# A change to a kernel

A Trainium2 kernel in raw Bass. Each change is traced through the code before it is run; then its result is given, and at the end why.

## The inputs

From the reference program:

~~~python
kernel_name = 'mk_adaln_d2_jaxref_r8_d7b011'
~~~

The reference program's inputs, by name, type and shape:

~~~text
L0_attn_x: float32 [4, 512, 256]
L0_attn_qkv_w: float32 [256, 6144]
L0_attn_qkv_b: float32 [6144]
L0_attn_out_w: float32 [2048, 256]
L0_attn_out_b: float32 [256]
L0_ffn_amp_w: float32 [256, 256]
L0_ffn_amp_b: float32 [256]
L0_ffn_ph_w: float32 [256, 256]
L0_ffn_ph_b: float32 [256]
L0_ffn_ent_w: float32 [2, 256, 1024]
L0_ffn_ent_b: float32 [2, 1024]
L0_ffn_ent_pw: float32 [2, 1024, 256]
L0_ffn_ent_pb: float32 [2, 256]
L0_ffn_path_w: float32 [2, 2, 256, 256]
L0_ffn_path_b: float32 [2, 2, 256]
L0_ffn_phase: float32 [2, 2, 256]
L0_ffn_ln3_g: float32 [2, 256]
L0_ffn_ln3_b: float32 [2, 256]
L0_ffn_ln4_g: float32 [2, 256]
L0_ffn_ln4_b: float32 [2, 256]
L0_c: float32 [4, 256]
L0_wmod: float32 [256, 1536]
L1_attn_w_qkv: float32 [768, 256]
L1_attn_b_qkv: float32 [768]
L1_attn_w_out: float32 [256, 256]
L1_attn_b_out: float32 [256]
L1_ffn_lut: float32 [16]
L1_ffn_gate_idx: int32 [688, 256]
L1_ffn_up_idx: int32 [688, 256]
L1_ffn_down_idx: int32 [256, 688]
L1_c: float32 [4, 256]
L1_wmod: float32 [256, 1536]
~~~

## The kernel

This version passes the check below. Parts that the changes do not touch are left out, as marked.

~~~python
import concourse.bass as bass
from concourse import mybir
F32 = mybir.dt.float32
F16 = mybir.dt.float16
I32 = mybir.dt.int32
ALU = mybir.AluOpType
ACT = mybir.ActivationFunctionType
AX = mybir.AxisListType
ds = bass.ds
P = 128
B, S, D = 4, 512, 256
KT = D // P
TB = S // P
NT = B * TB
H = 16
HD = 128
QKW, VW = 2 * H * HD, H * HD
LE, PWN, EW = 2, 2, 1024
EC = EW // P
INTER = 688
IC = -(-INTER // P)
LASTI = INTER - (IC - 1) * P
LUTN = 16
IDXW = 2 * KT * INTER + IC * D
EPS = 1e-5
WS = 16.0
PS = 16.0
MASKED = 1e30
VALUE_UNITS = B * H
NSTEP = B * H
CHUNK = 1024
C_QKVB = 0
C_AMPB = C_QKVB + 3 * H
C_PHB = C_AMPB + KT
C_LN = C_PHB + KT
C_B1 = C_LN + 4 * LE * KT
C_ENTB = C_B1 + 3 * KT
NCOL = C_ENTB + LE * EC
R_OUTB, R_ENTPB, R_PATHB, R_PHASE, R_LN4G, R_LN4B, R_BOUT = 0, 1, 3, 7, 11, 12, 13
NROW = 14
DCHUNK = IDXW // 4
QTILES = (3, 2, 0, 1)
SOFF = {3: 0, 2: 512, 0: 896, 1: 1024}
SW = 1280
JOFF = {0: 0, 1: 512, 2: 896, 3: 1152}
PT_UNITS = ((1,), (2, 3), (0,))
class Kit:
    def __init__(self, nc):
        self.nc = nc
        self.n = 0
    def sem(self, name):
        self.n += 1
        return self.nc.alloc_semaphore(name)
    def sb(self, name, shape, dt):
        return self.nc.alloc_sbuf_tensor(name, shape, dt)
    def at(self, name, shape, dt, offset):
        return self.nc.alloc_sbuf_tensor_at(name, shape, dt, offset=offset)
def wait_apart(e, sem, value, passed):
    e.wait_ge(sem, value)
    if not isinstance(value, int):
        e.sem_inc(passed, 1)
def split3(pe, out, pairs, **kw):
    terms = []
    for (ah, al), (bh, bl) in pairs:
        terms += [(ah, bh), (ah, bl), (al, bh)]
    for i, (a, b) in enumerate(terms):
        ins = pe.matmul(out, a, b, start=(i == 0), stop=(i == len(terms) - 1), **kw)
    return ins
def build(nc, A, upto=9):
    k = Kit(nc)
    base = nc.sbuf_base + 31 & ~31
    slab = nc.alloc_sbuf_tensor("slab", [P, (nc.sbuf_usable_end - base) // 4 - 24], F32)
    base = base
    cur = [base]
    def place(name, shape, dt, at=None):
        n = 1
        for d in shape[1:]:
            n *= d
        n *= 2 if dt == F16 else 4
        if at is None:
            at = cur[0]
            cur[0] = (at + n + 31) & ~31
        assert at + n <= nc.sbuf_usable_end, (name, at + n)
        t = k.at(name, shape, dt, at)
        return t, at, at + ((n + 31) & ~31)
    def new(name, shape, dt):
        return place(name, shape, dt)[0]
    def region(nbytes):
        at = cur[0]
        cur[0] = (at + nbytes + 31) & ~31
        return at
# ... lines 92 to 99 left out
    stats = new("stats", [P, NT, 6], F32)
# ... lines 101 to 103 left out
    rstd = new("rstd", [P, NT], F32)
# ... lines 105 to 109 left out
    BIG = region(128 * 1024)
    DEC = region(2 * IDXW * 2)
    WORK = region(21 * 1024)
    end = cur[0]
    assert end <= nc.sbuf_usable_end, end - nc.sbuf_usable_end
    def layout(start):
        p = [start]
        def f(name, shape, dt):
            t, _, p[0] = place(name, shape, dt, p[0])
            return t
        f.pos = p
        return f
# ... lines 122 to 124 left out
    WV = big0.pos[0]
    wv_hi = big0("wv_hi", [P, KT, VW], F16)
    wv_lo = big0("wv_lo", [P, KT, VW], F16)
    WO = big0.pos[0]
# ... lines 129 to 132 left out
    STAGE = big0.pos[0]
    stg = layout(STAGE)
    NSTAGE = 4
# ... lines 136 to 157 left out
    before = layout(DEC)
# ... lines 159 to 169 left out
    bank = [nc.alloc_psum_tensor(f"bank{i}", [P, 512], F32) for i in range(8)]
    gate_rows = nc.dram_tensor("gate_rows", [2 * 2 * B * KT, P], F32, kind="Internal").ap()
    SA, CA, GA, SB, CB, GB = (KT * i for i in range(6))
    s_passed = k.sem("waits_passed")
    def load_gate(sp, layer, which, sem):
        r0 = (layer * 2 + which) * B * KT
        src = gate_rows[r0:r0 + B * KT, :].rearrange("r d -> (r d)")
        return sp.dma_start(gate[:], bass.AP(tensor=src.tensor, offset=src.offset, ap=[[0, P], [1, B * D]])
                            ).then_inc(sem, 16)
    class LayerNorm:
        def __init__(self, tag, xq, tq, banks, layer, scale, shift):
            self.xq, self.tq, self.banks = xq, tq, banks
            self.layer, self.scale, self.shift = layer, scale, shift
            self.stats, self.vareps, self.rstd, self.xn, self.turned, self.tmp, self.hi, self.lo = (
                k.sem(f"{tag}_{n}") for n in ("stats", "vareps", "rstd", "xn", "turned", "modulated", "hi", "lo"))
        def free_slots(self, v):
            v.sem_inc(self.turned, 2 * KT)
            v.sem_inc(self.tmp, KT)
            v.sem_inc(self.lo, 2 * KT)
        def vector(self, v, b0):
            self.normalise(v, b0)
            self.modulate(v, b0)
        def normalise(self, v, b0):
            for sl in range(2):
                b = 2 * b0 + sl
                for t in range(TB):
                    v.bn_stats(stats[:, b * TB + t, :], x[:, b * TB + t, :]).then_inc(self.stats, 1)
                v.wait_ge(self.stats, (TB + 5) * b + TB)
                combine_stats(v, self.stats, b, (TB + 5) * b + TB, EPS).then_inc(self.vareps, 1)
            for sl in range(2):
                b = 2 * b0 + sl
                v.wait_ge(self.rstd, b + 1)
                v.wait_ge(self.turned, KT * b + KT)
                for t in range(TB):
                    v.tensor_scalar(self.xq[sl][:, t, :], x[:, b * TB + t, :], mean[:, ds(b * TB + t, 1)],
                                    rstd[:, ds(b * TB + t, 1)], ALU.subtract, ALU.mult).then_inc(self.xn, 1)
        def modulate(self, v, b0):
            for sl in range(2):
                b = 2 * b0 + sl
                for c in range(KT):
                    v.wait_ge(self.turned, 2 * KT + KT * b + c + 1)
                    v.wait_ge(self.lo, KT * b + c + 1)
                    v.tensor_scalar(self.tq[sl][:, c, :], self.banks[c][:, :],
                                    modT[:, self.layer, self.scale + c, ds(b, 1)],
                                    modT[:, self.layer, self.shift + c, ds(b, 1)], ALU.mult, ALU.add
                                    ).then_inc(self.tmp, 1)
        def gpsimd(self, g, b0):
            self.inverse(g, b0)
            self.split_lo(g, b0)
        def inverse(self, g, b0):
            for sl in range(2):
                b = 2 * b0 + sl
                g.wait_ge(self.vareps, b + 1)
                g.tensor_tensor(rstd[:, ds(b * TB, TB)], vareps[:, ds(b * TB, TB)], mhalf[:, ds(b * TB, TB)],
                                ALU.pow).then_inc(self.rstd, 1)
        def split_lo(self, g, b0):
            for sl in range(2):
                b = 2 * b0 + sl
                for c in range(KT):
                    g.wait_ge(self.hi, KT * b + c + 1)
                    g.tensor_tensor(hT_lo[:, c, ds(b * S, S)], self.tq[sl][:, c, :],
                                    hT_hi[:, c, ds(b * S, S)], ALU.subtract).then_inc(self.lo, 1)
        def scalar(self, act, b0):
            for sl in range(2):
                b = 2 * b0 + sl
                for c in range(KT):
                    act.wait_ge(self.tmp, KT + KT * b + c + 1)
                    act.activation(hT_hi[:, c, ds(b * S, S)], self.tq[sl][:, c, :], ACT.Copy).then_inc(self.hi, 1)
        def tensor(self, pe, b0):
            for sl in range(2):
                b = 2 * b0 + sl
                for c in range(KT):
                    pe.wait_ge(self.tmp, KT * b + c + 1)
                    for t in range(TB):
                        if c == 0:
                            pe.wait_ge(self.xn, b * TB + t + 1)
                        ins = pe.transpose(self.banks[c][:, t * P:(t + 1) * P],
                                           self.xq[sl][:, t, c * P:(c + 1) * P], ident[:, :])
                    ins.then_inc(self.turned, 1)
        def wait_parts(self, pe, b):
            pe.wait_ge(self.lo, 2 * KT + KT * b + KT)
    def combine_stats(v, sem, b, done, eps, negative=None):
        tiles = ds(b * TB, TB)
        even_mean, even_m2 = stats[:, tiles, 1], stats[:, tiles, 2]
        odd_mean, odd_m2 = stats[:, tiles, 4], stats[:, tiles, 5]
        dif, tot, m2, dd = (half_var[:, i, tiles] for i in range(4))
        v.tensor_tensor(dif, even_mean, odd_mean, ALU.subtract).then_inc(sem, 1)
        v.tensor_tensor(tot, even_mean, odd_mean, ALU.add).then_inc(sem, 1)
        v.scalar_tensor_tensor(m2, even_m2, D * eps, odd_m2, ALU.add, ALU.add).then_inc(sem, 1)
        v.wait_ge(sem, done + 2)
        out, half = (mean, 0.5) if negative is None else (negative, -0.5)
        v.tensor_scalar(out[:, tiles], tot, half, None, ALU.mult).then_inc(sem, 1)
        v.scalar_tensor_tensor(dd, dif, 0.25, dif, ALU.mult, ALU.mult).then_inc(sem, 1)
        v.wait_ge(sem, done + 5)
        return v.scalar_tensor_tensor(vareps[:, tiles], m2, 1.0 / D, dd, ALU.mult, ALU.add)
# ... lines 265 to 277 left out
    MOD_GROUPS = ((0, (0, 1, 2, 3)), (0, tuple(range(4, 12))), (1, (4, 5, 10, 11)), (1, (0, 1, 2, 3, 6, 7, 8, 9)))
    def chunk_view(t, c):
        if t is wo_hi or t is wo_lo:
            return t[:, c:c + H // 2, :]
        return t[:, :, c:c + CHUNK]
    def stage_view(i, t):
        if t is wo_hi or t is wo_lo:
            return stage[i % NSTAGE][:, :].rearrange("p (h n) -> p h n", h=H // 2)
        return stage[i % NSTAGE][:, :].rearrange("p (k n) -> p k n", k=KT)
    with nc.Block() as block:
# ... lines 288 to 314 left out
        def _(g):
            g.memset(ident[:], 0.0).then_inc(s_const, 1)
            for i in range(LUTN):
                g.memset(entry[:, i:i + 1], float(i)).then_inc(s_const, 1)
            g.memset(ones16[:], 1.0).then_inc(s_const, 1)
            g.memset(mhalf[:], -0.5).then_inc(s_const, 1)
            g.wait_ge(s_const, LUTN + 3)
            g.affine_select(out=ident[:], in_=ident[:], pattern=[[-1, P]], compare_op=ALU.not_equal, fill=1.0,
                            base=0, channel_multiplier=1).then_inc(s_const, 1)
            for b0 in range(B // 2):
                ln0.gpsimd(g, b0)
        def chunk_parts(e, i):
            src, c, hi, lo, sign = chunks[i]
            if e is nc.scalar:
                e.wait_ge(s_stage[i % NSTAGE], 16 * (i // NSTAGE + 1))
                e.activation(chunk_view(hi, c), stage_view(i, hi), ACT.Copy, scale=sign * WS).then_inc(s_whi, 1)
            else:
                e.wait_ge(s_whi, i + 1)
                e.scalar_tensor_tensor(chunk_view(lo, c), stage_view(i, hi), sign * WS, chunk_view(hi, c),
                                       ALU.mult, ALU.subtract).then_inc(s_wlo, 1)
        vring = bank[0:2] + bank[6:8]
        VCH = 2
        LATE = 3
        first_values = [(u // TB, u % TB) for u in range(3 * TB)]
        @block.scalar
        def _(act):
            act.preload_act_table(ACT.Exp)
            act.wait_ge(s_c, 16)
            act.activation(sig[:], cT[:], ACT.Exp, scale=-1.0).then_inc(s_sig, 1)
            chunk_parts(act, 0)
            chunk_parts(act, 1)
# ... lines 346 to 357 left out
            def modulation(i):
                layer, tiles = MOD_GROUPS[i]
                pe.wait_ge(s_wmod, 16 * (layer + 1))
                if i >= 2:
                    pe.wait_ge(s_mread, i - 1)
                for j in tiles:
                    for c in range(KT):
                        ins = pe.matmul(bank[4 + i % 2][:, j * B:(j + 1) * B], wmod[:, c, j * P:(j + 1) * P],
                                        sil[:, (layer * KT + c) * B:(layer * KT + c + 1) * B],
                                        start=(c == 0), stop=(c == KT - 1))
                ins.then_inc(s_modp, 1)
# ... lines 369 to 461 left out
            def _(sp):
                sp.dma_start(A["dbg16"].rearrange("p (a n) -> p a n", a=4)[:, 0:2, :], hT_hi[:]).then_inc(s_dbg, 16)
                sp.dma_start(A["dbg16"].rearrange("p (a n) -> p a n", a=4)[:, 2:4, :], hT_lo[:]).then_inc(s_dbg, 16)
                sp.dma_start(A["out"], x[:]).then_inc(s_dbg, 16)
                sp.dma_start(A["dbg"], gate[:]).then_inc(s_dbg, 16)
                sp.wait_ge(s_dbg, 64)
# ... lines 468 to 516 left out
    FIRST = 0
# ... lines 518 to 541 left out
    def gate_pair():
        return gate[:].rearrange("p (b d) -> p b d", b=B)
    with nc.Block() as block:
        @block.sync
        def _(sp):
            sp.dma_start(outb[:], bass.AP(tensor=A["rows"].tensor, offset=R_OUTB * D, ap=[[0, P], [1, D]])
                         ).then_inc(s_rows, 16)
            sp.wait_ge(s_rows, 16)
            for r0, n in ((R_PHASE, 4), (R_LN4G, 2)):
                sp.dma_start(rows[:, r0 - R_PHASE:r0 - R_PHASE + n, :].rearrange("p r d -> p (r d)"),
                             bass.AP(tensor=A["rows"].tensor, offset=r0 * D, ap=[[0, P], [1, n * D]])
                             ).then_inc(s_rows2, 16)
            sp.dma_start(amph[:], A["amph"]).then_inc(s_amph, 16)
            sp.wait_ge(s_vlo, VALUE_UNITS)
            sp.dma_start(entwT[0][:], A["entwT"][:, 0]).then_inc(s_ent[0], 16)
            sp.dma_start(entpw[0][:], A["entpw"][:, 0]).then_inc(s_ent[0], 16)
        @block.gpsimd
        def _(g):
# ... lines 560 to 562 left out
            g.affine_select(out=dist[:], in_=dist[:], pattern=[[-1, S]], compare_op=ALU.is_ge, fill=MASKED,
                            base=S - P, channel_multiplier=1).then_inc(s_dist, 1)
            g.tensor_scalar(slopes[:], slopes[:], WS * WS, 1.0, ALU.mult, ALU.mult).then_inc(s_dist, 1)
            g.wait_ge(s_dist, 3)
            def alibi_of(head):
                g.tensor_tensor(alibi[:], dist[:], slopes[:, ds(head, 1)].broadcast_to([P, S]), ALU.mult
                                ).then_inc(s_alibi, 1)
# ... lines 570 to 594 left out
        def _(act):
            act.preload_act_table(ACT.Exp)
            act.wait_ge(s_bcol, 3)
            def value_parts(tt, g, u):
                act.wait_ge(s_vmm, u + 1)
                return lambda bk: act.activation(v_hi[:, tt, ds(g * 512, 512)], bk[:, :], ACT.Copy
                                                 ).then_inc(s_vhi, 1)
            def q_part(n1, head):
                act.wait_ge(s_qmm, n1 + 1)
                act.activation(q_hi[:], pr[1][:, :], ACT.Identity, bias=bcol[:, ds(head, 1)]).then_inc(s_qhi, 1)
            def k_part(n1, head):
                act.wait_ge(s_kmm, n1 + 1)
                act.activation(k_hi[:], pr[0][:, :], ACT.Identity, bias=bcol[:, ds(H + head, 1)]
                               ).then_inc(s_khi, 1)
# ... lines 609 to 637 left out
        def _(v):
            v.tensor_scalar(bcol[:, 0:H], cols[:, C_QKVB:C_QKVB + H], -WS, None, ALU.mult).then_inc(s_bcol, 1)
            v.tensor_scalar(bcol[:, H:2 * H], cols[:, C_QKVB + H:C_QKVB + 2 * H], WS, None, ALU.mult
                            ).then_inc(s_bcol, 1)
            v.tensor_scalar(bcol[:, 2 * H:3 * H], cols[:, C_QKVB + 2 * H:C_QKVB + 3 * H], WS * PS, None,
                            ALU.mult).then_inc(s_bcol, 1)
            v.wait_ge(s_bcol, 3)
            def value_lo(tt, g, u, bk):
                v.wait_ge(s_vhi, u + 1)
                v.tensor_tensor(v_lo[:, tt, ds(g * 512, 512)], bk[:, :], v_hi[:, tt, ds(g * 512, 512)],
                                ALU.subtract).then_inc(s_vlo, 1)
            def q_low(n1, head):
                v.wait_ge(s_qhi, n1 + 1)
                v.scalar_tensor_tensor(q_lo[:], pr[1][:, :], bcol[:, ds(head, 1)], q_hi[:], ALU.add,
                                       ALU.subtract).then_inc(s_qlo, 1)
            def k_low(n1, head):
                v.wait_ge(s_khi, n1 + 1)
                v.scalar_tensor_tensor(k_lo[:], pr[0][:, :], bcol[:, ds(H + head, 1)], k_hi[:], ALU.add,
                                       ALU.subtract).then_inc(s_klo, 1)
            q_low(0, 0)
            k_low(0, 0)
            v.wait_ge(s_lut, 16)
            v.tensor_scalar(lutb[:, 0, :], lutb[:, 0, :], WS, None, ALU.mult).then_inc(s_lut, 1)
            v.wait_ge(s_lut, 17)
            v.tensor_copy(lut16[:], lutb[:, 0, :]).then_inc(s_lut, 1)
# ... lines 663 to 667 left out
            def weights(part, r):
                return (wdec_hi, wdec_lo)[part][:, r * DCHUNK:(r + 1) * DCHUNK]
            def decode_hot(n, m, r):
                if isinstance(m, int) and m == FIRST:
                    v.wait_ge(s_idx, 17)
                else:
                    v.wait_ge(s_dec, 4 * n - 8)
                for part in range(2):
                    out = onehot[:, part, :] if not (isinstance(m, int) and m == FIRST) else weights(part, r)
                    v.tensor_scalar(out, idx16[:, r * DCHUNK:(r + 1) * DCHUNK],
                                    entry[:, ds(m, 1)], lutb[:, 1 + part, ds(m, 1)], ALU.is_equal, ALU.mult
                                    ).then_inc(s_dec, 1)
            def decode_add(n, m, part, r):
                if not (isinstance(m, int) and m == FIRST):
                    w = weights(part, r)
                    v.wait_ge(s_dec, 4 * n - 8 + 2)
                    v.tensor_tensor(w, w, onehot[:, part, :], ALU.add).then_inc(s_dec, 1)
            def step(n, s, nxt_b, nxt_h, prev_h, values, tt, boundary, b, m, last=False, **_):
                if not last:
                    v.wait_ge(s_alibi, n + 1)
                    for i, t in enumerate(QTILES):
                        w = (t + 1) * P
                        wait_apart(v, s_scored, 4 * n + (1, 3, 3, 4)[i], s_passed)
                        v.tensor_tensor_reduce(prob[:, SOFF[t]:SOFF[t] + w], score_out[t], alibi[:, S - w:S],
                                               1.0 / (WS * WS), 3e38, ALU.add, ALU.min, smin[:, t:t + 1]
                                               ).then_inc(s_masked, 1)
                    decode_hot(n, m, tt)
# ... lines 695 to 717 left out
                if boundary:
                    v.wait_ge(s_omm, n)
                    for i in range(2):
                        v.wait_ge(s_xadd, 5 * b - 4)
                        v.scalar_tensor_tensor(osum[:, 2 * i:2 * i + 2, :],
                                               oa[i][:, :].rearrange("p (t d) -> p t d", t=2),
                                               1.0 / (WS * PS * WS),
                                               gate[:, ds((b - 1) * D, D)].unsqueeze(1).broadcast_to([P, 2, D]),
                                               ALU.mult, ALU.mult).then_inc(s_oread, 1)
            run_steps(v, step)
        @block.tensor
        def _(pe):
            def project(out, hi, lo, col, b):
                return split3(pe, out, [((hi[:, c, ds(col, P)], lo[:, c, ds(col, P)]),
                                         (hT_hi[:, c, ds(b * S, S)], hT_lo[:, c, ds(b * S, S)]))
                                        for c in range(KT)])
            def values_of(b, tt, g, bk):
                tok = b * S + tt * P
                return split3(pe, bk[:, :], [((hT_hi[:, c, ds(tok, P)], hT_lo[:, c, ds(tok, P)]),
                                              (wv_hi[:, c, ds(g * 512, 512)], wv_lo[:, c, ds(g * 512, 512)]))
                                             for c in range(KT)]).then_inc(s_vmm, 1)
            project(pr[1][:, :], wqk_hi, wqk_lo, 0, 0).then_inc(s_qmm, 1)
            project(pr[0][:, :], wqk_hi, wqk_lo, H * HD, 0).then_inc(s_kmm, 1)
            def step(n, s, nxt_b, nxt_h, prev_h, values, tt, boundary, out_first, b, no_values, last=False, **_):
                def score(t):
                    w = (t + 1) * P
                    split3(pe, score_out[t], [((q_hi[:, t * P:w], q_lo[:, t * P:w]), (k_hi[:, 0:w], k_lo[:, 0:w]))]
                           ).then_inc(s_scored, 1)
                def turn(u):
                    o = 0
                    for j in PT_UNITS[u]:
                        for t in range(j, TB):
                            ins = pe.transpose(turned_bank[u][:, o:o + P],
                                               prob[:, SOFF[t] + j * P:SOFF[t] + (j + 1) * P], ident[:, :])
                            o += P
                    ins.then_inc(s_turned, 1)
# ... lines 754 to 762 left out
                if prev_h is not None:
                    pe.wait_ge(s_ptlo, 3 * n)
                    col = prev_h * HD
                    terms = []
                    for j in range(TB):
                        o, w = JOFF[j], (TB - j) * P
                        for vp, pp in ((v_hi, pt_hi), (v_hi, pt_lo), (v_lo, pt_hi)):
                            terms.append((j, vp[:, j, ds(col, HD)], pp[:, o:o + w]))
                    for i, (j, a, p_) in enumerate(terms):
                        ins = pe.matmul(pr[0][:, j * P:512], a, p_, start=(i == 0), stop=(i == len(terms) - 1))
# ... lines 773 to 800 left out
    def dump_x():
        s_dbg = k.sem("dbg")
        with nc.Block() as block:
            @block.sync
            def _(sp):
                sp.dma_start(A["out"], x[:]).then_inc(s_dbg, 16)
                sp.wait_ge(s_dbg, 16)
# ... lines 808 to 825 left out
    NSL = 3
    hq = [b2(f"hq{i}", [P, KT, S], F32) for i in range(NSL)]
    AFTER = b2.pos[0]
    gg = b2("gg", [P, B, D], F32)
    xnq = [b2(f"xnq{i}", [P, TB, D], F32) for i in range(NSL)]
    TANH = b2.pos[0]
    tanh = b2("tanh", [P, KT, B * S], F32)
    assert b2.pos[0] <= st1.pos[0], b2.pos[0] - st1.pos[0]
    wk2 = layout(WORK)
    nmr = wk2("nmr", [P, NT], F32)
    nmean = wk2("nmean", [P, NT], F32)
    turnm = wk2("turnm", [P, LE * PWN, D], F32)
    sigm = wk2("sigm", [P, KT, B * S], F32)
# ... lines 839 to 853 left out
    s_wq1, s_bout, s_gate3, s_whi3, s_wlo3 = (k.sem(n) for n in ("wq1_in", "bout_in", "gate3_in", "w1_hi", "w1_lo"))
    ln1 = LayerNorm("ln1", xnq[0:2], hq[0:2], bank[6:8], 0, CB, SB)
    s_path, s_gate2 = (k.sem(n) for n in ("path_in", "gate2_in"))
    (s_ahi, s_alo, s_ph, s_mod2, s_wp, s_whi2, s_wlo2, s_wmm, s_brow, s_wready, s_z, s_act2) = (
        k.sem(n) for n in ("amph_hi_done", "amph_lo_done", "phase_turns", "path_mod", "stage_w", "stage_w_hi",
                           "stage_w_lo", "ent_product", "bias_row", "stage_w_ready", "z_psum", "z_act"))
    (s_wrap, s_sin, s_gg, s_xb, s_h, s_hhi, s_hlo, s_mm, s_st, s_ve, s_rs, s_xn, s_tn, s_fin, s_xb2) = (
        k.sem(n) for n in ("wrapped", "sine", "gate_ln4", "x_bias", "h_new", "h_hi", "h_lo", "stage_mm",
                           "stage_stats", "stage_vareps", "stage_rstd", "stage_xn", "stage_turned",
                           "stage_gated", "x_stage_added"))
    SQRT2 = 2.0 ** 0.5
    TWO_PI = 6.283185
    PI_ = 3.1415925
    ROUND = 12582912.0
    g4, b4 = rows[:, 4, :], rows[:, 5, :]
    ORDER = (0, 1, 3, 2)
    NU = 4 * B
    LAST = 3 * B
    def units(e, first, body, last):
        first()
        with e.Fori(0, LAST // NSL) as i:
            for s in range(NSL):
                body(NSL * i + s, s)
        last()
    def into_x(v, b, add):
        v.wait_ge(s_xn, NSL * TB + TB * (LAST + b) + TB)
        xq = xnq[(LAST + b) % NSL]
        v.tensor_tensor(xq[:], xq[:], gg[:, b, :].unsqueeze(1).broadcast_to([P, TB, D]), ALU.mult
                        ).then_inc(s_fin, 1)
        if add:
            into_x_sum(v, b)
    def into_x_sum(e, b):
        xb = x[:, b * TB:(b + 1) * TB, :]
        e.wait_ge(s_fin, b + 1)
        e.tensor_tensor(xb, xb, xnq[(LAST + b) % NSL][:], ALU.add).then_inc(s_xb2, 1)
    with nc.Block() as block:
        @block.sync
        def _(sp):
            sp.dma_start(brows[:].rearrange("p r d -> p (r d)"), A["rows"][:, R_ENTPB * D:R_PHASE * D]
                         ).then_inc(s_path, 16)
            sp.dma_start(path[:], A["path"]).then_inc(s_path, 16)
            load_gate(sp, 0, 1, s_gate2)
            sp.dma_start(entwT[1][:], A["entwT"][:, 1]).then_inc(s_ent[1], 16)
            sp.dma_start(entpw[1][:], A["entpw"][:, 1]).then_inc(s_ent[1], 16)
            sp.wait_ge(s_wready, 2 * LE)
            sp.dma_start(wq1[:], A["wqkv1"]).then_inc(s_wq1, 16)
            sp.dma_start(wo1[:], A["wout1"]).then_inc(s_wq1, 16)
            sp.dma_start(boutb[:], bass.AP(tensor=A["rows"].tensor, offset=R_BOUT * D, ap=[[0, P], [1, D]])
                         ).then_inc(s_bout, 16)
# ... lines 903 to 905 left out
            sp.wait_ge(s_bout, 16)
        @block.gpsimd
        def _(g):
            ln1.gpsimd(g, 0)
            ln1.gpsimd(g, 1)
            g.wait_ge(s_gate2, 16)
            g.wait_ge(s_rows2, 32)
            for b in range(B):
                g.tensor_tensor(gg[:, b, :], gate[:, b * D:(b + 1) * D], g4, ALU.mult).then_inc(s_gg, 1)
            g.wait_ge(s_gg, B)
            for b in range(B):
                gb_ = gate[:, b * D:(b + 1) * D]
                g.tensor_tensor(gb_, gb_, b4, ALU.mult).then_inc(s_gg, 1)
            g.wait_ge(s_gg, 2 * B)
            g.wait_ge(ln1.xn, NT)
            with g.Fori(0, B) as b:
                for t in range(TB):
                    xt = x[:, b * TB + t, :]
                    g.tensor_tensor(xt, xt, gate[:, ds(b * D, D)], ALU.add).then_inc(s_xb, 1)
            with g.Fori(0, B) as b:
                for c in range(KT):
                    g.wait_ge(s_hhi, KT * b + c + 1)
                    g.tensor_tensor(hT_lo[:, c, ds(b * S, S)], sigm[:, c, ds(b * S, S)],
                                    hT_hi[:, c, ds(b * S, S)], ALU.subtract).then_inc(s_hlo, 1)
            def inverse(kk):
                tiles = ds((kk % B) * TB, TB)
                g.wait_ge(s_ve, kk + 1)
                g.tensor_tensor(rstd[:, tiles], vareps[:, tiles], mhalf[:, tiles], ALU.pow).then_inc(s_rs, 1)
                g.wait_ge(s_rs, 2 * kk + 1)
                g.tensor_tensor(nmr[:, tiles], nmean[:, tiles], rstd[:, tiles], ALU.mult).then_inc(s_rs, 1)
            def first():
                inverse(0)
                inverse(1)
            def body(j, s):
                inverse(j + 2)
                b = j % B
                for c in range(KT):
                    g.wait_ge(s_hhi, KT * (B + j) + c + 1)
                    g.tensor_tensor(hT_lo[:, c, ds(b * S, S)], hq[s][:, c, :], hT_hi[:, c, ds(b * S, S)],
                                    ALU.subtract).then_inc(s_hlo, 1)
            def last():
                g.wait_ge(s_xb, NT)
                inverse(NU - 2)
                inverse(NU - 1)
                ln2.gpsimd(g, 0)
            units(g, first, body, last)
        @block.scalar
        def _(act):
            act.preload_act_table(ACT.Sin)
            act.wait_ge(s_amph, 16)
            act.activation(amph_hi[:], amph[:], ACT.Copy, scale=WS).then_inc(s_ahi, 1)
            act.wait_ge(s_ph, 2)
            act.activation(turnm[:], turnm[:], ACT.Sin, scale=-TWO_PI).then_inc(s_ph, 1)
            act.preload_act_table(ACT.Sigmoid)
            ln1.scalar(act, 0)
            def z_act(b):
                for w in range(2):
                    for f in range(KT):
                        act.wait_ge(s_z, 4 * b + 2 * w + f + 1)
                        bc = (C_AMPB, C_PHB)[w] + f
                        act.activation((sigm, tanh)[w][:, f, ds(b * S, S)], bank[2 * w + f][:, :],
                                       (ACT.Sigmoid, ACT.Tanh)[w], bias=cols[:, bc:bc + 1], scale=1.0 / WS
                                       ).then_inc(s_act2, 1)
            def weight_hi(i):
                act.wait_ge(s_wp, i + 1)
                act.activation(wst_hi[:, ORDER[i], :, :], wst[:], ACT.Copy, scale=WS).then_inc(s_whi2, 1)
            z_act(0)
            ln1.scalar(act, 1)
            for b in range(1, B):
                weight_hi(b - 1)
                z_act(b)
            act.preload_act_table(ACT.Sin)
            def sine(b):
                act.wait_ge(s_wrap, 2 * b + 2)
                act.activation(tanh[:, :, ds(b * S, S)], tanh[:, :, ds(b * S, S)], ACT.Sin, scale=PI_
                               ).then_inc(s_sin, 1)
            def sine_hi(b):
                act.wait_ge(s_h, KT * b + KT)
                for c in range(KT):
                    act.activation(hT_hi[:, c, ds(b * S, S)], sigm[:, c, ds(b * S, S)], ACT.Copy
                                   ).then_inc(s_hhi, 1)
            sine(0)
            with act.Fori(1, B) as b:
                sine(b)
                sine_hi(b - 1)
            sine_hi(B - 1)
            weight_hi(3)
            def normalise(kk, s):
                act.wait_ge(s_rs, 2 * kk + 2)
                act.wait_ge(s_tn, KT * kk + KT)
                for t in range(TB):
                    col = ds((kk % B) * TB + t, 1)
                    act.activation(xnq[s][:, t, :], bank[2 * s + t // 2][:, (t % 2) * D:(t % 2 + 1) * D],
                                   ACT.Identity, bias=nmr[:, col], scale=rstd[:, col]).then_inc(s_xn, 1)
            def first():
                normalise(0, 0)
                normalise(1, 1)
            def body(j, s):
                b = j % B
                for c in range(KT):
                    act.wait_ge(s_h, KT * (B + j) + c + 1)
                    act.activation(hT_hi[:, c, ds(b * S, S)], hq[s][:, c, :], ACT.Copy).then_inc(s_hhi, 1)
                normalise(j + 2, (s + 2) % NSL)
            def last():
                act.wait_ge(s_wq1, 32)
                act.activation(wq1_hi[:, :, 0:D], wq1[:, :, 0:D], ACT.Copy, scale=-WS).then_inc(s_whi3, 1)
                act.activation(wq1_hi[:, :, D:3 * D], wq1[:, :, D:3 * D], ACT.Copy, scale=WS).then_inc(s_whi3, 1)
                act.activation(wo1_hi[:], wo1[:], ACT.Copy, scale=WS).then_inc(s_whi3, 1)
                normalise(NU - 2, (NU - 2) % NSL)
                act.wait_ge(s_xb2, 1)
                act.wait_ge(s_rs, 2 * NU)
                s = (NU - 1) % NSL
                for t in range(TB):
                    col = (B - 1) * TB + t
                    act.activation(xnq[s][:, t, :], bank[2 * s + t // 2][:, (t % 2) * D:(t % 2 + 1) * D],
                                   ACT.Identity, bias=nmr[:, col:col + 1], scale=rstd[:, col:col + 1]
                                   ).then_inc(s_xn, 1)
                ln2.scalar(act, 0)
            units(act, first, body, last)
        @block.tensor
        def _(pe):
            def z(b):
                ln1.wait_parts(pe, b)
                for w in range(2):
                    for f in range(KT):
                        pe.wait_ge(s_act2, 4 * b + 2 * w + f + 1)
                        split3(pe, bank[2 * w + f][:, :],
                               [((amph_hi[:, w, c, f * P:(f + 1) * P], amph_lo[:, w, c, f * P:(f + 1) * P]),
                                 (hT_hi[:, c, ds(b * S, S)], hT_lo[:, c, ds(b * S, S)]))
                                for c in range(KT)]).then_inc(s_z, 1)
            def ent_product(l):
                pe.wait_ge(s_ent[l], 32)
                for dt in range(KT):
                    for kc in range(EC):
                        ins = pe.matmul(bank[4][:, dt * D:(dt + 1) * D], entwT[l][:, kc, dt * P:(dt + 1) * P],
                                        entpw[l][:, kc, :], start=(kc == 0), stop=(kc == EC - 1))
                for kc in range(EC):
                    ins = pe.matmul(bank[5][0:1, 0:D], cols[:, C_ENTB + l * EC + kc:C_ENTB + l * EC + kc + 1],
                                    entpw[l][:, kc, :], start=(kc == 0), stop=(kc == EC - 1))
                ins.then_inc(s_wmm, 1)
# ... lines 1046 to 1054 left out
            pe.wait_ge(s_act2, 4 + 4 * B)
            def product(kk, s):
                st, b = kk // B, kk % B
                pe.wait_ge(s_hlo, KT * kk + KT)
                for t in range(TB):
                    if t % 2 == 0:
                        pe.wait_ge(s_xn, TB * kk + t + 2)
                    tok = b * S + t * P
                    out = bank[2 * s + t // 2][:, (t % 2) * D:(t % 2 + 1) * D]
# ... lines 1064 to 1074 left out
            def first():
                pe.wait_ge(s_wready, 2 * LE - 1)
                product(0, 0)
                product(1, 1)
                pe.wait_ge(s_wready, 2 * LE)
            def body(j, s):
                product(j + 2, (s + 2) % NSL)
                pe.wait_ge(s_xn, NSL * TB + TB * j + TB)
                for c in range(KT):
                    pe.wait_ge(s_h, KT * (B + j - 1) + c + 1)
                    for t in range(TB):
                        ins = pe.transpose(bank[6 + c][:, t * P:(t + 1) * P], xnq[s][:, t, c * P:(c + 1) * P],
                                           ident[:, :])
                    ins.then_inc(s_tn, 1)
            def last():
                product(NU - 2, (NU - 2) % NSL)
                product(NU - 1, (NU - 1) % NSL)
                ln2.tensor(pe, 0)
            units(pe, first, body, last)
        @block.vector
        def _(v):
            ln1.free_slots(v)
            v.sem_inc(s_act2, 4)
            v.sem_inc(s_xn, NSL * TB)
            v.sem_inc(s_tn, NSL * KT)
            ln1.normalise(v, 0)
            v.wait_ge(s_rows2, 32)
# ... lines 1102 to 1110 left out
            v.scalar_tensor_tensor(amph_lo[:].rearrange("p a k d -> p (a k d)"),
                                   amph[:].rearrange("p a k d -> p (a k d)"), WS,
                                   amph_hi[:].rearrange("p a k d -> p (a k d)"),
                                   ALU.mult, ALU.subtract).then_inc(s_alo, 1)
# ... lines 1115 to 1131 left out
            def stage_weight(i, n):
                st = ORDER[i]
                l = st // 2
                if st % 2:
                    v.tensor_tensor(wst[:], path[:, l, 0, :, :], path[:, l, 1, :, :], ALU.add).then_inc(s_mod2, 1)
                    v.tensor_tensor(wrow[:], brows[0:1, LE + 2 * l, :], brows[0:1, LE + 2 * l + 1, :], ALU.add
                                    ).then_inc(s_brow, 1)
                    n += 1
                else:
                    v.wait_ge(s_wmm, l + 1)
                    for c in range(KT):
                        v.tensor_copy(wst[:, c, :], bank[4][:, c * D:(c + 1) * D]).then_inc(s_mod2, 1)
                    n += 2
                    v.tensor_tensor(wrow[:], bank[5][0:1, 0:D], brows[0:1, l, :], ALU.add
                                    ).then_inc(s_brow, 1)
                v.wait_ge(s_brow, 3 * i + 1)
                v.tensor_scalar(brow_hi[:, st, :], wrow[:], WS, None, ALU.mult).then_inc(s_brow, 1)
                v.wait_ge(s_mod2, n)
                for c in range(KT):
                    diag = wst[:, c, c * P:(c + 1) * P]
                    v.tensor_tensor(diag, diag, ident[:], ALU.add).then_inc((s_mod2, s_wp)[c], 1)
                v.wait_ge(s_brow, 3 * i + 2)
                v.scalar_tensor_tensor(brow_lo[:, st, :], wrow[:], WS, brow_hi[:, st, :], ALU.mult, ALU.subtract
                                       ).then_inc(s_brow, 1)
                v.wait_ge(s_whi2, i + 1)
                v.scalar_tensor_tensor(wst_lo[:, st, :, :].rearrange("p k d -> p (k d)"),
                                       wst[:].rearrange("p k d -> p (k d)"), WS,
                                       wst_hi[:, st, :, :].rearrange("p k d -> p (k d)"), ALU.mult, ALU.subtract
                                       ).then_inc(s_wlo2, 1)
                v.wait_ge(s_brow, 3 * i + 3)
                v.wait_ge(s_wlo2, i + 1)
                v.sem_inc(s_wready, 1)
                return n + 1
            for i in range(3):
                n = stage_weight(i, n)
            def wrap(b):
                th = tanh[:, :, ds(b * S, S)]
                v.wait_ge(s_act2, 4 + 4 * b + 4)
                v.tensor_scalar(hq[2][:], th, 0.75, -2.0, ALU.is_gt, ALU.mult).then_inc(s_wrap, 1)
                v.wait_ge(s_wrap, 2 * b + 1)
                v.scalar_tensor_tensor(th, hq[2][:], 0.25, th, ALU.add, ALU.add).then_inc(s_wrap, 1)
            def sine_times(b):
                v.wait_ge(s_sin, b + 1)
                for c in range(KT):
                    sg = sigm[:, c, ds(b * S, S)]
                    v.scalar_tensor_tensor(sg, tanh[:, c, ds(b * S, S)], SQRT2, sg, ALU.mult, ALU.mult
                                           ).then_inc(s_h, 1)
            wrap(0)
            with v.Fori(1, B) as b:
                v.wait_ge(s_wrap, 2 * b)
                wrap(b)
                sine_times(b - 1)
            sine_times(B - 1)
            stage_weight(3, n)
            def statistics(kk, s):
                b = kk % B
                for t in range(TB):
                    v.wait_ge(s_mm, TB * kk + 2 * (t // 2) + 2)
                    v.bn_stats(stats[:, ds(b * TB + t, 1), :].rearrange("p a n -> p (a n)"),
                               bank[2 * s + t // 2][:, (t % 2) * D:(t % 2 + 1) * D]).then_inc(s_st, 1)
                v.wait_ge(s_st, (TB + 5) * kk + TB)
                combine_stats(v, s_st, b, (TB + 5) * kk + TB, EPS * WS * WS, nmean
                              ).then_inc(s_ve, 1)
            def first():
                statistics(0, 0)
                statistics(1, 1)
            def body(j, s):
                statistics(j + 2, (s + 2) % NSL)
                st = j // B
                for c in range(KT):
                    gc = C_LN + (st % 2) * 2 * LE * KT + (st // 2) * KT + c
                    v.wait_ge(s_tn, NSL * KT + KT * j + c + 1)
                    v.wait_ge(s_hlo, KT * (B + j - NSL) + c + 1)
                    v.tensor_scalar(hq[s][:, c, :], bank[6 + c][:, :], cols[:, ds(gc, 1)],
                                    cols[:, ds(gc + LE * KT, 1)], ALU.mult, ALU.add).then_inc(s_h, 1)
            def last():
                v.wait_ge(s_gg, B)
                v.wait_ge(s_xb, NT)
                into_x(v, 0, True)
                statistics(NU - 2, (NU - 2) % NSL)
                into_x(v, 1, True)
                statistics(NU - 1, (NU - 1) % NSL)
                v.wait_ge(s_xb2, 2)
                ln2.free_slots(v)
                ln2.normalise(v, 0)
                ln2.modulate(v, 0)
                for i, (o, w, sg) in enumerate(((0, D, -WS), (D, 2 * D, WS))):
                    v.wait_ge(s_whi3, i + 1)
                    v.scalar_tensor_tensor(wq1_lo[:, :, o:o + w], wq1[:, :, o:o + w], sg, wq1_hi[:, :, o:o + w],
                                           ALU.mult, ALU.subtract).then_inc(s_wlo3, 1)
# ... lines 1222 to 1248 left out
    NEXT = t3c.pos[0]
# ... lines 1250 to 1255 left out
    with nc.Block() as block:
        @block.gpsimd
        def _(g):
            into_x_sum(g, 2)
            into_x_sum(g, 3)
            ln2.inverse(g, 1)
            ln2.split_lo(g, 1)
        @block.scalar
        def _(act):
            act.preload_act_table(ACT.Exp)
            act.wait_ge(s_bc3, 3)
            def projections(b):
                for i in range(2 * KT):
                    act.wait_ge(s_pmm, 6 * b + i + 1)
                    act.activation(qk1_hi[:, i, ds(b * S, S)], bank[i][:, :], ACT.Identity,
                                   bias=bcol1[:, i:i + 1]).then_inc(s_phi, 1)
                for i in range(2):
                    act.wait_ge(s_pmm, 6 * b + 4 + i + 1)
                    act.activation(v1_hi[:, ds(b * TB + 2 * i, 2), :], bank[4 + i][:, :].rearrange(
                        "p (t d) -> p t d", t=2), ACT.Copy).then_inc(s_phi, 1)
# ... lines 1276 to 1281 left out
        def _(v):
            v.sem_inc(s_plo, 6)
            into_x(v, 2, False)
            into_x(v, 3, False)
            v.scalar_tensor_tensor(wo1_lo[:], wo1[:], WS, wo1_hi[:], ALU.mult, ALU.subtract).then_inc(s_wlo3, 1)
            for i, sc_ in enumerate((-WS, WS, WS * PS)):
                v.tensor_scalar(bcol1[:, KT * i:KT * i + KT], cols[:, C_B1 + KT * i:C_B1 + KT * i + KT], sc_, None,
                                ALU.mult).then_inc(s_bc3, 1)
            v.wait_ge(s_bc3, 3)
            def projections(b):
                for i in range(2 * KT):
                    v.wait_ge(s_phi, 6 * b + i + 1)
                    v.scalar_tensor_tensor(qk1_lo[:, i, ds(b * S, S)], bank[i][:, :], bcol1[:, i:i + 1],
                                           qk1_hi[:, i, ds(b * S, S)], ALU.add, ALU.subtract).then_inc(s_plo, 1)
                for i in range(2):
                    v.wait_ge(s_phi, 6 * b + 4 + i + 1)
                    v.tensor_tensor(v1_lo[:, ds(b * TB + 2 * i, 2), :], bank[4 + i][:, :].rearrange(
                        "p (t d) -> p t d", t=2), v1_hi[:, ds(b * TB + 2 * i, 2), :], ALU.subtract
                        ).then_inc(s_plo, 1)
# ... lines 1301 to 1329 left out
    (s_sc1, s_mn1, s_mb1, s_ex1, s_iv1, s_nm1, s_tn1, s_th1, s_tl1, s_cm1, s_ch1, s_cl1, s_om1, s_or1, s_xa1,
     s_gb1) = (
        k.sem(n) for n in ("scored1", "min1", "min1_scaled", "exp1", "inverse1", "normalised1", "turned1",
                           "pt1_hi_done", "pt1_lo_done", "ctx1_mm", "ctx1_hi_done", "ctx1_lo_done", "out1_mm",
                           "out1_read", "x1_added", "gate_bout"))
    SCALE1 = 1.0 / (WS * WS * D ** 0.5)
    TURNS = ((2, 0), (3, 1), (0, 4), (1, 5))
    def run1(e, step):
        step(0, first=True, last=False)
        with e.Fori(1, B) as i:
            step(i, first=False, last=False)
        step(B, first=False, last=True)
    with nc.Block() as block:
        @block.gpsimd
        def _(g):
# ... lines 1345 to 1347 left out
            def step(i, first, last):
# ... lines 1349 to 1353 left out
                if last:
                    ln3.inverse(g, 0)
                if not first:
                    for t in range(TB):
# ... lines 1358 to 1367 left out
        def _(act):
            act.preload_act_table(ACT.Exp)
            def step(i, first, last):
                if not last:
                    for t in range(TB):
                        act.wait_ge(s_mb1, TB * i + t + 1)
                        act.activation(prob1[:, t, :], bank[t][:, :], ACT.Exp, bias=sminb[:, t:t + 1],
                                       scale=-SCALE1, accum_out=ssum1[:, t:t + 1]).then_inc(s_ex1, 1)
                if not first:
                    for c in range(KT):
                        act.wait_ge(s_cm1, KT * (i - 1) + c + 1)
                        act.activation(ctx1_hi[:, c, :], bank[6 + c][:, :], ACT.Identity,
                                       bias=bcol1[:, 2 * KT + c:2 * KT + c + 1]).then_inc(s_ch1, 1)
                if last:
                    ln3.scalar(act, 0)
# ... lines 1383 to 1388 left out
        def _(v):
            v.sem_inc(s_or1, 2)
            def step(i, first, last):
# ... lines 1392 to 1417 left out
                if not first:
                    for q in range(2):
                        v.wait_ge(s_om1, 2 * (i - 1) + q + 1)
                        v.wait_ge(s_xa1, 5 * i - 1)
                        v.scalar_tensor_tensor(osum1[:, 2 * q:2 * q + 2, :],
                                               bank[2 + q][:, :].rearrange("p (t d) -> p t d", t=2),
                                               1.0 / (WS * PS * WS),
                                               gate[:, ds((i - 1) * D, D)].unsqueeze(1).broadcast_to([P, 2, D]),
                                               ALU.mult, ALU.mult).then_inc(s_or1, 1)
# ... lines 1427 to 1485 left out
    GW = KT * INTER
    def dec(w, which, c, o):
        if which < 2:
            a = which * GW + c * INTER + o * P
            return w[:, a:a + (P if o < IC - 1 else LASTI)]
        return w[0:(P if c < IC - 1 else LASTI), 2 * GW + c * D:2 * GW + (c + 1) * D]
    with nc.Block() as block:
        @block.sync
        def _(sp):
            load_gate(sp, 1, 1, s_gate4)
            with sp.Fori(0, B) as b:
                sp.wait_ge(s_xout, b + 2)
                sp.dma_start(A["out"][:, ds(b * TB, TB), :], x[:, ds(b * TB, TB), :]).then_inc(s_stored, 16)
            sp.wait_ge(s_stored, 16 * B)
        @block.gpsimd
        def _(g):
            ln3.inverse(g, 1)
            def products(b):
                for oc in range(IC):
                    w = P if oc < IC - 1 else LASTI
                    g.wait_ge(s_mhi, IC * b + oc + 1)
                    g.tensor_tensor(mT_lo[0:w, oc, ds(b * S, S)], prod[oc % 2][0:w, :],
                                    mT_hi[0:w, oc, ds(b * S, S)], ALU.subtract).then_inc(s_mlo, 1)
            products(0)
            ln3.split_lo(g, 1)
            with g.Fori(1, B) as b:
                products(b)
# ... lines 1513 to 1515 left out
            def silu_of(b, oc):
                w = P if oc < IC - 1 else LASTI
                act.wait_ge(s_gmm, IC * b + oc + 1)
                act.wait_ge(s_prod, IC * b + oc + 1)
                act.activation(silu[oc % 2][0:w, :], bank[oc % 2][0:w, :], ACT.Silu, scale=1.0 / WS
                               ).then_inc(s_silu, 1)
            def hi_of(b, oc):
                w = P if oc < IC - 1 else LASTI
                act.wait_ge(s_prod, 2 + IC * b + oc + 1)
                act.activation(mT_hi[0:w, oc, ds(b * S, S)], prod[oc % 2][0:w, :], ACT.Copy).then_inc(s_mhi, 1)
            def products(b):
                silu_of(b, 0)
                for oc in range(1, IC):
                    silu_of(b, oc)
                    hi_of(b, oc - 1)
                hi_of(b, IC - 1)
# ... lines 1532 to 1542 left out
            def products(b):
                for oc in range(IC):
                    w = P if oc < IC - 1 else LASTI
                    v.wait_ge(s_umm, IC * b + oc + 1)
                    v.wait_ge(s_silu, IC * b + oc + 1)
                    v.wait_ge(s_mlo, IC * b + oc + 1)
                    v.scalar_tensor_tensor(prod[oc % 2][0:w, :], bank[2 + oc % 2][0:w, :], 1.0 / WS,
                                           silu[oc % 2][0:w, :], ALU.mult, ALU.mult).then_inc(s_prod, 1)
            def down_out(b):
                v.wait_ge(s_xout, b + 1)
                for q in range(2):
                    v.wait_ge(s_dmm, 2 * b + q + 1)
                    v.scalar_tensor_tensor(osum4[:, 2 * q:2 * q + 2, :],
                                           bank[6 + q][:, :].rearrange("p (t d) -> p t d", t=2), 1.0 / WS,
                                           gate[:, ds(b * D, D)].unsqueeze(1).broadcast_to([P, 2, D]),
                                           ALU.mult, ALU.mult).then_inc(s_dread, 1)
                v.wait_ge(s_dread, 2 + 2 * b + 2)
                xb = x[:, ds(b * TB, TB), :]
                v.tensor_tensor(xb, xb, osum4[:], ALU.add).then_inc(s_xout, 1)
# ... lines 1562 to 1570 left out
            def gate_up(b):
                ln3.wait_parts(pe, b)
                for oc in range(IC):
                    w = P if oc < IC - 1 else LASTI
                    wait_apart(pe, s_prod, IC * b + oc + 1, s_passed)
                    for which, sem in ((0, s_gmm), (1, s_umm)):
                        split3(pe, bank[2 * which + oc % 2][0:w, :],
                               [((dec(wdec_hi, which, c, oc), dec(wdec_lo, which, c, oc)),
                                 (hT_hi[:, c, ds(b * S, S)], hT_lo[:, c, ds(b * S, S)])) for c in range(KT)]
                               ).then_inc(sem, 1)
# ... lines 1581 to 1599 left out
def host_layout(inputs):
    import numpy as np
    n = {key: np.asarray(v) for key, v in inputs.items()}
    def feat(w):
        return np.ascontiguousarray(w.reshape(-1, P, w.shape[-1]).transpose(1, 0, 2))
    def col(v):
        return v.reshape(-1, P).T
    a = {}
# ... lines 1608 to 1620 left out
    a["slopes"] = np.tile(np.array([1.0 / 2.0 ** (i / 2.0) for i in range(H)], np.float32), (P, 1))
# ... lines 1622 to 1639 left out
def kernel(**inputs):
    import concourse.bacc as bacc
    from concourse.bass_utils import run_bass_kernel_spmd
    nc = bacc.Bacc("TRN2", target_bir_lowering=False, num_devices=1)
    arrays = {f"in_{name}": a for name, a in host_layout(inputs).items()}
    aps = {name[3:]: nc.dram_tensor(name, a.shape, mybir.dt.from_np(a.dtype), kind="ExternalInput").ap()
           for name, a in arrays.items()}
    aps["out"] = nc.dram_tensor("out", (P, NT, D), F32, kind="ExternalOutput").ap()
    build(nc, aps)
    r = run_bass_kernel_spmd(nc, [arrays], core_ids=[0])
    y = r.results[0]["out"]
    return y.reshape(P, NT, D).transpose(1, 0, 2).reshape(B, S, D)
~~~

## The check

Each version is built for the chip and then run in the instruction-level simulator with its race detector on. The run must end, and the outputs must be finite and agree with the reference within bounds. A version can fail by a data race, a semaphore race, a deadlock, NaN or inf, wrong values, a read of memory that it has not written, or a refusal by the build. The simulator fills memory that was never written with NaN and refuses most reads of bytes that still belong to an earlier tile.

## Change 1, to the kernel above

~~~diff
--- before.py
+++ after.py
@@ -927,17 +927,17 @@
                     g.wait_ge(s_hhi, KT * b + c + 1)
                     g.tensor_tensor(hT_lo[:, c, ds(b * S, S)], sigm[:, c, ds(b * S, S)],
                                     hT_hi[:, c, ds(b * S, S)], ALU.subtract).then_inc(s_hlo, 1)
-            def inverse(kk):
-                tiles = ds((kk % B) * TB, TB)
+            def inverse(kk, s):
+                tiles = ds(s * TB, TB)
                 g.wait_ge(s_ve, kk + 1)
                 g.tensor_tensor(rstd[:, tiles], vareps[:, tiles], mhalf[:, tiles], ALU.pow).then_inc(s_rs, 1)
                 g.wait_ge(s_rs, 2 * kk + 1)
                 g.tensor_tensor(nmr[:, tiles], nmean[:, tiles], rstd[:, tiles], ALU.mult).then_inc(s_rs, 1)
             def first():
-                inverse(0)
-                inverse(1)
+                inverse(0, 0)
+                inverse(1, 1)
             def body(j, s):
-                inverse(j + 2)
+                inverse(j + 2, (s + 2) % NSL)
                 b = j % B
                 for c in range(KT):
                     g.wait_ge(s_hhi, KT * (B + j) + c + 1)
@@ -945,8 +945,8 @@
                                     ALU.subtract).then_inc(s_hlo, 1)
             def last():
                 g.wait_ge(s_xb, NT)
-                inverse(NU - 2)
-                inverse(NU - 1)
+                inverse(NU - 2, (NU - 2) % NSL)
+                inverse(NU - 1, (NU - 1) % NSL)
                 ln2.gpsimd(g, 0)
             units(g, first, body, last)
         @block.scalar
@@ -994,7 +994,7 @@
                 act.wait_ge(s_rs, 2 * kk + 2)
                 act.wait_ge(s_tn, KT * kk + KT)
                 for t in range(TB):
-                    col = ds((kk % B) * TB + t, 1)
+                    col = ds(s * TB + t, 1)
                     act.activation(xnq[s][:, t, :], bank[2 * s + t // 2][:, (t % 2) * D:(t % 2 + 1) * D],
                                    ACT.Identity, bias=nmr[:, col], scale=rstd[:, col]).then_inc(s_xn, 1)
             def first():
@@ -1016,9 +1016,9 @@
                 act.wait_ge(s_rs, 2 * NU)
                 s = (NU - 1) % NSL
                 for t in range(TB):
-                    col = (B - 1) * TB + t
+                    col = ds(s * TB + t, 1)
                     act.activation(xnq[s][:, t, :], bank[2 * s + t // 2][:, (t % 2) * D:(t % 2 + 1) * D],
-                                   ACT.Identity, bias=nmr[:, col:col + 1], scale=rstd[:, col:col + 1]
+                                   ACT.Identity, bias=nmr[:, col], scale=rstd[:, col]
                                    ).then_inc(s_xn, 1)
                 ln2.scalar(act, 0)
             units(act, first, body, last)
@@ -1184,13 +1184,12 @@
             sine_times(B - 1)
             stage_weight(3, n)
             def statistics(kk, s):
-                b = kk % B
                 for t in range(TB):
                     v.wait_ge(s_mm, TB * kk + 2 * (t // 2) + 2)
-                    v.bn_stats(stats[:, ds(b * TB + t, 1), :].rearrange("p a n -> p (a n)"),
+                    v.bn_stats(stats[:, s * TB + t, :],
                                bank[2 * s + t // 2][:, (t % 2) * D:(t % 2 + 1) * D]).then_inc(s_st, 1)
                 v.wait_ge(s_st, (TB + 5) * kk + TB)
-                combine_stats(v, s_st, b, (TB + 5) * kk + TB, EPS * WS * WS, nmean
+                combine_stats(v, s_st, s, (TB + 5) * kk + TB, EPS * WS * WS, nmean
                               ).then_inc(s_ve, 1)
             def first():
                 statistics(0, 0)
~~~

### Trace

1. The diff, hunk by hunk.
 - GpSimd `inverse(kk, s)`: `tiles` goes from `ds((kk % B) * TB, TB)` to `ds(s * TB, TB)`; it touches `vareps`, `mhalf`, `rstd`, `nmean`, `nmr`. The calls pass 0, 1, `(s + 2) % NSL`, `(NU - 2) % NSL`, `(NU - 1) % NSL`.
 - ScalarE `normalise`: `col = ds(s * TB + t, 1)` for `nmr` and `rstd`.
 - ScalarE `last()`: the column for unit `NU - 1` goes from `(B - 1) * TB + t` to `ds(s * TB + t, 1)`.
 - VectorE `statistics`: `stats[:, s * TB + t, :]`, and `combine_stats` takes `s` in place of `b`, so `half_var`, `nmean` and `vareps` move too.
 No semaphore, wait, bank or shape changes. The small columns shrink from four groups of four tiles to three.

2. Legality and indices. `s` is a Python int at each call, so `ds(s * TB + t, 1)` gives a [P, 1] operand and `stats[:, s * TB + t, :]` gives [P, 6], the same form as `stats[:, b * TB + t, :]` in `LayerNorm.normalise`. In `units`, j = 3i + s, so unit j + 2 has slot (s + 2) % 3 on all three engines. NU = 16: unit 14 takes slot 2 and unit 15 takes slot 0. Producer and consumer agree on the group for each unit: first trip j = 0 handles unit 2 in slot 2; a middle trip j = 6 handles unit 8 in slot 2; the last j = 11 handles unit 13 in slot 1. The mapping closes.

3. Is reuse after three units ordered, where it was four? Take kk and kk + 3. `product(kk + 3)` waits `s_xn >= TB * (kk + 3) + t + 2` at t = 0 and t = 2. The vector engine preloads `s_xn` with 12, so at t = 2 the value is 4kk + 16, which means that all four activations of `normalise(kk)` have completed. For kk = 0, the value is 16: 12 preloaded plus 4.
 `statistics(kk + 3)` waits at t = 0 for `s_mm >= 4(kk + 3) + 2`, and at t = 2 for two more. The body of `product` is partly left out, but its printed `s_xn` waits stand ahead of the products, and the `s_mm` wait has to cover the matmuls it reads. `normalise(kk)` itself waited for `s_rs >= 2kk + 2`, hence `inverse(kk)` had finished reading `vareps` and `nmean`. So `combine_stats` for kk + 3 may write `nmean` and `vareps`, and `stats` was read by `combine_stats(kk)` long before. `inverse(kk + 3)` waits `s_ve >= kk + 4`, which stands behind the t = 2 chain, so `rstd` and `nmr` are no longer read by `normalise(kk)`. Reuse inside the stage closes.

4. Start of the stage, against ln1. ln1 uses groups 0 to 3 of `stats`, `vareps` and `rstd`. Before its first stage inverse, GpSimd has `g.wait_ge(ln1.xn, NT)`, which covers all 16 reads of `rstd` by `ln1.normalise`. Those reads are on VectorE, which issues `statistics` later, and ln1's `vareps` was read by `ln1.inverse` before `ln1.rstd` rose. Unit 3 now lands in group 0 rather than 3, which is no earlier use than that of unit 0. This end closes.

5. End of the stage, against ln2. `ln2.normalise(v, 0)` and `ln2.gpsimd(g, 0)` work on b = 0 and 1, that is groups 0 and 1 of `stats`, `half_var`, `vareps`, `mean` and `rstd`. In the earlier code, units 14 and 15 were in groups 2 and 3, disjoint from ln2's. Now unit 14 is in group 2 and unit 15 is in group 0. Question: is unit 15's use of group 0 finished before ln2 writes group 0?

6. `vareps` group 0, tiles 0 to 3. VectorE in `last()`: `statistics(NU - 1, (NU - 1) % NSL)` writes `vareps[:, 0:4]` and raises `s_ve` to 16. GpSimd reads those bytes in `inverse(15, 0)` after `g.wait_ge(s_ve, kk + 1)`, value 16.
 VectorE then runs `v.wait_ge(s_xb2, 2)`, `ln2.free_slots(v)` and `ln2.normalise(v, 0)`. The last has four `bn_stats`, `v.wait_ge(self.stats, ...)`, and `combine_stats(v, self.stats, 0, ...)`, whose final instruction writes `vareps[:, 0:4]`.
 What does VectorE wait for between the two writes? `s_xb2 >= 2` is met by `into_x_sum` for b = 0 and 1, both on VectorE; those follow `into_x`, whose largest wait is `s_xn >= 12 + 4 * 13 + 4 = 68`, that is `normalise(13)`. `free_slots` holds only `sem_inc`. `self.stats` is raised by VectorE itself. None of these depends on `s_rs` reaching 31, which is what shows that the read of unit 15 ended. So the second write of `vareps[:, 0:4]` and GpSimd's read for unit 15 are unordered.

7. Could GpSimd's progress be implied by something else? ScalarE waits `s_rs >= 2 * NU` before unit 15's activations, but VectorE's next wait on that result is outside the path: `into_x(v, 3, False)` is in the following block. The Trainium skill's architecture page says that engines run in parallel and synchronise only through semaphores, so VectorE's distance in program order from its own first write does not hold back GpSimd's read. No edge is found.

8. `rstd` group 0. `ln2.inverse(g, 0)` for b = 0 waits `self.vareps >= 1`, raised by VectorE, then writes `rstd[:, 0:4]`. ScalarE reads `rstd[:, 0]` to `rstd[:, 3]` in `last()` after `act.wait_ge(s_rs, 2 * NU)`. GpSimd raises `s_rs` to 32 with `nmr` of unit 15 and then goes directly into `ln2.gpsimd(g, 0)`; it has no wait on `s_xn` there. ScalarE may still be reading the four columns when GpSimd overwrites them. A second unordered pair, of the same cause.

9. Group 1 and the rest. Unit 13 uses group 1. `into_x(v, 1, True)` waits `s_xn >= 68`, so `normalise(13)` has ended before VectorE enters ln2, and GpSimd's write of `rstd` group 1 waits `self.vareps >= 2` from VectorE. That closes. Unit 14 in group 2 meets ln2 only through `ln2.inverse(g, 1)` in the following block, away from group 0. `nmr` and `nmean` are not used by ln2, which writes `mean`. `stats` group 0 was read by `combine_stats` for unit 15, whose `v.wait_ge(sem, done + 5)` covers the three readers before ln2's `bn_stats`. That closes.

10. Weighing. Shapes, legality, waits inside the stage and the start of the stage all hold, and no count changes, so a deadlock is not in view. The fault is at the tail: unit 15 moved from group 3 to group 0, which ln2 reuses at once. The first pair is VectorE's write of `vareps[:, 0:4]` in ln2 against GpSimd's read in `inverse(15, 0)`; the second is GpSimd's write of `rstd[:, 0:4]` against ScalarE's last normalise. No semaphore path orders either pair on any schedule, so the race detector should report a data race, ahead of any wrong value that might follow.

Verdict before the run: it fails with a data race (chance of passing: 4 in 100).

### Result

The version failed with a data race.

~~~text
RaceCondition: Single-core race (core 0)
WRITE(vareps_60) without proper synchronization with prior op READ(vareps_60) which is Pool instruction #483, but this WRITE is only synchronized with Pool instructions through #480.
Prior Instruction I-5857 :  PL TensorTensor wait:S[stage_vareps]>=16 out=[dt.float32@rstd_61_set:[[16, 128], [1, 4]]] in=[dt.float32@vareps_60_set:[[16, 128], [1, 4]], dt.float32@mhalf_56_set:[[16, 128], [1, 4]]] op=AluOpType.pow  update:S[stage_rstd]++1
Current Instruction I-7623 : DVE TensorScalarPtr wait:S[ln2_stats]>=9 out=[dt.float32@vareps_60_set:[[16, 128], [1, 4]]] in=[dt.float32@half_var_59_set+32:[[64, 128], [1, 4]], 0.00390625, dt.float32@half_var_59_set+48:[[64, 128], [1, 4]]] op0=AluOpType.mult reverse0=False op1=AluOpType.add reverse1=False apply_transpose=False is_tensor_scalar_addr=False is_scalar_tensor_tensor=True is_tensor_tensor_scan=False negate_second_output=False  update:S[ln2_vareps]++1
~~~

## Trying a fix

Step 6 found this: I-5857 is the pow of `inverse(15, 0)`, waiting `stage_vareps` >= 16; I-7623 is ln2's write of `vareps[:, 0:4]` at `ln2_stats` >= 9. A repair must also close step 8's `rstd` pair; one VectorE wait on unit 15's activations serves both.

~~~diff
--- before.py
+++ after.py
@@ -1212,4 +1212,5 @@
                 statistics(NU - 1, (NU - 1) % NSL)
                 v.wait_ge(s_xb2, 2)
+                v.wait_ge(s_xn, NSL * TB + TB * NU)
                 ln2.free_slots(v)
                 ln2.normalise(v, 0)
~~~

`s_xn` reaches 12 + 64 = 76 only after unit 15's activations, which waited for `s_rs` >= 32, so its pow is over too. GpSimd's ln2 write of `rstd` follows `ln2.vareps`, raised after the new wait. The risk is a deadlock, but unit 15 needs only `s_xb2` >= 1 and the statistics VectorE has already issued. All four activations raise `s_xn`, so the count is reachable. A hidden race over left-out lines remains possible but unlikely. Chance of passing: 94 in 100.

The patched version passed the check.

The run passed, and the patched version was not run on a chip. The wait cures both pairs and keeps the three groups. No run separated the `rstd` pair. It gives up the overlap of ln2's `bn_stats` with unit 15's activations, which write none of their bytes. "unit 15 needs only" is false: ScalarE also waits for `s_rs` >= 32 and, earlier in `last()`, `s_wq1` >= 32; neither depends on the new wait.

## Why change 1 failed

A write must be synchronised with the earlier read of the same bytes on another engine; the rule comes from the message. Before the change, unit 15 sat in group 3 and unit 14 in group 2, clear of ln2's groups 0 and 1 in this block.

A chip could be harmed: the architecture page calls unsynchronised access to the same memory a real hazard, and a late Pool read would take ln2's values (not run).

The trace in hindsight. Step 6 decided it.

Step 9 is false in "meets ln2 only through `ln2.inverse(g, 1)`": that call waits for `self.vareps` >= 3, which needs a `combine_stats` on group 2 too, in lines left out.

Step 3 rested partly on `product`, whose `s_mm` increments are left out; the patched version keeps the three-unit reuse, so the check finds no fault there.

Step 8's second pair, `rstd` columns 0 to 3, is not named by the message; the code supports it.

To carry over. When a rotation over small per-unit columns is shortened, check which group the final units land in, and whether the next phase writes that group with a wait that covers their last readers on the other engines.
